# A change to a kernel

A Trainium2 kernel in raw Bass. Each change is traced through the code before it is run; then its result is given, and at the end why.

## The inputs

The reference program's inputs, by name, type and shape:

~~~text
x: float32 [6250, 128]
src: int32 [200000]
dst: int32 [200000]
L0_gnn_kernel: float32 [256, 128]
L0_gnn_bias: float32 [128]
L1_gnn_Wq: float32 [128, 128]
L1_gnn_bq: float32 [128]
L1_gnn_Wk: float32 [128, 128]
L1_gnn_bk: float32 [128]
L1_gnn_Wv: float32 [128, 128]
L1_gnn_bv: float32 [128]
L1_gnn_gamma: float32 [128]
L1_gnn_beta: float32 [128]
~~~

## The kernel

This version passes the check below. Parts that the changes do not touch are left out, as marked.

~~~python
from contextlib import ExitStack
import numpy as np
import concourse.bass as bass
from concourse import mybir
P = 128
FP32 = mybir.dt.float32
BF16 = mybir.dt.bfloat16
FP16 = mybir.dt.float16
I32 = mybir.dt.int32
ALU = mybir.AluOpType
ACT = mybir.ActivationFunctionType
AX = mybir.AxisListType
N_NODES = 6250
N_EDGES = 200000
D = 128
HEADS = 8
HEAD_DIM = D // HEADS
W = D + HEADS
# ... lines 19 to 26 left out
CHUNKS = -(-COLS // T)
# ... lines 28 to 37 left out
G = 3
# ... lines 39 to 47 left out
GSEMS = 18
# ... lines 49 to 54 left out
TILES = (N_EDGES + BINS * (P - 1)) // P
# ... lines 56 to 59 left out
GROUPS = -(-TILES // G)
TT = 13
SLOT_TILES = TT * P
assert GROUPS * G <= SLOT_TILES and slot_tiles(0) + 1 <= P
assert SLOT_TILES - N_EDGES // P <= P
REGS = 24
RING1 = 12
LANES = 2
LAG1 = 4
NT = 4
NODE_STEPS = -(-BINS // NT)
class Count:
    def __init__(self, sem):
        self.sem, self.n = sem, 0
    def inc(self, ins, by=1):
        ins.then_inc(self.sem, by)
        self.n += by
        return self.n
def build(nc, x, src, dst, k0, b0, wq, bq, wk, bk, wv, bv, gamma, beta, out):
# ... lines 79 to 82 left out
    def sem(name):
        return nc.semaphore(name).__enter__()
    def after(v, c, n=None):
        v.wait_ge(c.sem, c.n if n is None else n)
# ... lines 87 to 96 left out
    bank = [nc.psum_tensor(f"bank{i}", [P, 512], FP32).__enter__() for i in range(8)]
    ident = sb("ident", [P, P], FP32)
# ... lines 99 to 101 left out
    stats = sb("stats", [P, BINS, 6], FP32)
# ... lines 103 to 108 left out
    acc = sb("acc", [P, BINS, W], FP32)
# ... lines 110 to 119 left out
    earlier = sbp(sorting, "earlier", [P, P], FP16)
# ... lines 121 to 156 left out
    with ExitStack() as phase:
# ... lines 158 to 267 left out
        s_g = [sem(f"s_g{i}") for i in range(GSEMS)]
# ... lines 269 to 281 left out
        step0 = [sum(len(pieces(tiles_of(i), PB)) for i in range(k)) for k in range(CHUNKS + 1)]
        bins_of = pieces(BINS, RB)
        share = lambda i, n: bins_of[i * RANK_GROUPS // n:(i + 1) * RANK_GROUPS // n] if i < n else []
        group0 = [sum(groups0(i) for i in range(k)) for k in range(CHUNKS + 1)]
        tile0 = [sum(slot_tiles(i) for i in range(k)) for k in range(CHUNKS + 1)]
        added = [sum(cuts0(i) for i in range(k)) + g * G for k in range(CHUNKS) for g in range(groups0(k))]
        lots_of = lambda k: pieces(slot_tiles(k), GLOT)
        lot0 = [sum(len(lots_of(i)) for i in range(k)) for k in range(CHUNKS + 1)]
        lot_size = [b - a for k in range(CHUNKS) for a, b in lots_of(k)]
        arrived = lambda n: 16 * sum(lot_size[n % GSEMS:n + 1:GSEMS])
# ... lines 292 to 300 left out
        first_ranks = [(4 + i, bins_of[a:b]) for i, (a, b) in enumerate(pieces(RANK_GROUPS, 3))]
        beside = list(range(4 + len(first_ranks), 8 + len(first_ranks)))
        NEXT = beside[-1] + 1
        assert NEXT + step0[1] >= PAIRS + 5
# ... lines 305 to 308 left out
        with nc.Block() as block:
# ... lines 310 to 389 left out
            def _(g):
# ... lines 391 to 394 left out
                c_pool.inc(g.memset(ident[:, :], 0.0))
                c_pool.inc(g.memset(ones_b[:, :], 1.0))
                after(g, c_pool)
                c_pool.inc(g.affine_select(out=ident[:, :], in_=ident[:, :], compare_op=ALU.not_equal,
# ... lines 399 to 402 left out
                c_pool.inc(g.memset(acc[:, :, D:W0], 1.0))
# ... lines 404 to 408 left out
                assert c_pool.n == CONSTS
# ... lines 410 to 432 left out
                assert c_pool.n == WITH_B0
# ... lines 434 to 452 left out
                c.inc(g.tensor_copy(identb[:, :], ident[:, :]))
# ... lines 454 to 475 left out
                for k in range(CHUNKS):
                    g.wait_ge(s_dst, k + 1)
                    for m, (a, b) in enumerate(lots_of(k)):
# ... lines 479 to 482 left out
                        for t in range(a, b):
                            g.indirect_dma_start(out=got[:, (tile0[k] + t) % RING0, :], out_offset=None, in_=hk_d,
                                                 in_offset=bass.IndirectOffsetOnAxis(dst0[:, k % 2, t:t + 1], 0))\
                             .then_inc(s_g[(lot0[k] + m) % GSEMS], 16)
# ... lines 487 to 490 left out
                for i, (a, b) in enumerate(quads):
# ... lines 492 to 497 left out
            def _(v):
# ... lines 499 to 507 left out
                def payloads(a, b):
                    c.inc(v.tensor_scalar(out=tmp_i[:, a:b], in0=dst_e[:, a:b], scalar1=10, scalar2=None,
                                          op0=ALU.arith_shift_right))
                    c.inc(v.tensor_scalar(out=src_i[:, a:b], in0=src_i[:, a:b], scalar1=8.0, scalar2=8.0,
                                          op0=ALU.mult, op1=ALU.add))
# ... lines 513 to 515 left out
                    c.inc(v.tensor_tensor(out=halves[:, a:b, 1], in0=src_i[:, a:b], in1=tmp_i[:, a:b], op=ALU.add))
# ... lines 517 to 544 left out
                def bases(k):
# ... lines 546 to 550 left out
                    v.tensor_scalar(out=base_i[:, 0:m], in0=bank[2][0:BINS, 0:m], scalar1=lbs[:, k:k + 1],
                                    scalar2=None, op0=ALU.add).then_inc(s_pread, 1)
# ... lines 553 to 571 left out
                def digits(k, beside=()):
# ... lines 573 to 581 left out
                    c.inc(v.tensor_scalar(out=pos_i[:, 0:m], in0=pos[:, 0:m], scalar1=float(-BIG), scalar2=None,
                                          op0=ALU.add))
# ... lines 584 to 609 left out
                def values(q):
                    k, a, b = steps[q]
                    if a % OB == 0:
                        payloads_by_block(q)
                    if q >= 2:
                        v.wait_ge(s_plc, q - 1)
                    v.tensor_tensor(out=oh_t[:, q % 2, 0:b - a, :],
                                    in0=lanes_at.unsqueeze(1).to_broadcast([P, b - a, P]),
                                    in1=dig[:, 0, a:b].unsqueeze(2).to_broadcast([P, b - a, P]),
                                    op=ALU.is_equal).then_inc(s_val, 1)
                    shape = [P, BLK, JS, b - a]
                    v.tensor_tensor(
                        out=val[:, q % 2, :, :, 0:b - a],
                        in0=by_block[:, :, a % OB:a % OB + b - a].unsqueeze(2).to_broadcast(shape),
                        in1=oh_j[:, :, a:b].unsqueeze(1).to_broadcast(shape), op=ALU.mult).then_inc(s_val, 1)
                def slots(k):
                    v.wait_ge(s_low, k + 1)
                    after(v, c)
                    v.scalar_tensor_tensor(out=vv[:, :], in0=bank[4][:, P:2 * P], scalar=1024.0, in1=low[:, :],
                                           op0=ALU.mult, op1=ALU.add).then_inc(s_v, 1)
# ... lines 630 to 634 left out
                def incidences(k):
                    after(v, c)
                    c.inc(v.tensor_scalar(out=te_i[:, :], in0=lb[:, k, 1:BINS], scalar1=float(P - 1), scalar2=None,
                                          op0=ALU.add))
# ... lines 639 to 647 left out
                    c.inc(v.tensor_scalar(out=te[:, :], in0=te_i[:, :], scalar1=-1.0, scalar2=0.0,
                                          op0=ALU.add, op1=ALU.max))
# ... lines 650 to 665 left out
                    c.inc(v.tensor_reduce(out=cuts[:, :], in_=cmp[:, :, :], axis=AX.X, op=ALU.add))
                    after(v, c)
                    c.inc(v.tensor_scalar(out=lohi[:, :], in0=cuts[:, :], scalar1=tcol[:, 0:1], scalar2=None,
                                          op0=ALU.add))
# ... lines 670 to 676 left out
                def runs(k):
# ... lines 678 to 687 left out
                    v.tensor_tensor(out=run_row[:, k % 2, 1, :], in0=cum[0:1, :], in1=bin_at[0:1, :], op=ALU.add)\
                     .then_inc(s_runs, 1)
                    v.wait_ge(s_runs, k + 1)
                    c.inc(v.tensor_tensor(out=cum[:, :], in0=cum[:, :], in1=nb[:, :], op=ALU.add))
                def rows_of_slots(k):
                    v.wait_ge(s_vTs, k + 1)
                    v.wait_ge(s_bins, k + 1)
                    c.inc(v.tensor_scalar(out=binT[:, :, :].rearrange("p w j -> p (w j)"), in0=bank[2][:, 384:384 + P],
                                          scalar1=tcol_less[:, 0:1], scalar2=256.0, op0=ALU.add, op1=ALU.mult))
# ... lines 697 to 703 left out
                def cut_rows(k):
# ... lines 705 to 707 left out
                    c.inc(v.tensor_scalar(out=slot_f[:, :], in0=bank[2][0:1, 192:192 + INC],
                                          scalar1=float(tile0[k] % RING0), scalar2=None, op0=ALU.add))
# ... lines 710 to 715 left out
                def add(k, g):
# ... lines 717 to 725 left out
                    for i in range(members(k, g)):
                        if u or i:
                            v.wait_ge(s_a0, added[u] + i)
                        o = acc[:, bass.ds(regs[0][(i0 + i) % REGS], 1), 0:W0].rearrange("p a b -> p (a b)")
                        v.tensor_tensor(out=o, in0=o, in1=total0(u)[:, i * W0:(i + 1) * W0], op=ALU.add)\
                         .then_inc(s_a0, 1)
                def split_rest(u):
# ... lines 733 to 736 left out
                    v.scalar_tensor_tensor(out=rest[:, u % 4, 0:m, :], in0=acc[:, 2 * u:2 * u + m, 0:D], scalar=0.5,
# ... lines 738 to 742 left out
                def bin_tables():
                    v.wait_ge(s_rank, RANK_GROUPS * CHUNKS)
                    after(v, c)
                    v.tensor_tensor(out=end_row[:, :], in0=cum[0:1, :], in1=bin_at[0:1, :], op=ALU.add)\
                     .then_inc(s_ends, 1)
                    c.inc(v.tensor_scalar(out=tl_i[:, :], in0=cum[:, :], scalar1=float(P - 1), scalar2=None,
                                          op0=ALU.add))
# ... lines 750 to 756 left out
                    c.inc(v.tensor_tensor_scan(out=tend[:, :], data0=ones_t[:, :], data1=tl[:, :], initial=0.0,
                                               op0=ALU.mult, op1=ALU.add))
                    c.inc(v.tensor_scalar(out=step_b[:, :], in0=tl[:, :], scalar1=-1.0, scalar2=float(CAPT),
                                          op0=ALU.mult, op1=ALU.add))
# ... lines 761 to 765 left out
                    c.inc(v.tensor_reduce(out=bt_f[:, :], in_=reach[:, :, 0:BINS - 1], axis=AX.X, op=ALU.add))
# ... lines 767 to 771 left out
                    c.inc(v.tensor_reduce(out=moved[:, :], in_=reach[:, :, :], axis=AX.X, op=ALU.add))
                    after(v, c)
                    v.tensor_tensor(out=nat_row[:, :], in0=moved[:, :], in1=tile_id[:, :], op=ALU.add)\
                     .then_inc(s_nrow, 1)
                def normalise(i):
                    n0, n1 = x_lots[i]
                    v.wait_ge(s_x[i], 32 if n1 == BINS else 16)
                    for n in range(n0, n1):
                        c.inc(v.bn_stats(out=stats[:, n, :], in_=xs0[:, n, :]))
                    after(v, c)
                    for n in range(n0, n1):
                        c.inc(v.bn_aggr(out=mv[:, n, :], in_=stats[:, n, :]))
                    after(v, c)
                    v.tensor_scalar(out=rstd[:, n0:n1], in0=mv[:, n0:n1, 1], scalar1=1e-5, scalar2=None, op0=ALU.add)\
                     .then_inc(s_var0, 1)
                def scale(i):
                    n0, n1 = x_lots[i]
                    v.wait_ge(s_root0, i + 1)
                    c.inc(v.reciprocal(out=rstd[:, n0:n1], in_=rstd[:, n0:n1]))
                    after(v, c)
                    v.scalar_tensor_tensor(out=nbias[:, n0:n1], in0=mv[:, n0:n1, 0], scalar=-1.0, in1=rstd[:, n0:n1],
                                           op0=ALU.mult, op1=ALU.mult).then_inc(s_ln0, 1)
# ... lines 794 to 804 left out
                scale(0)
# ... lines 806 to 808 left out
                scale(1)
                pair(3)
                normalise(2)
                scale(2)
# ... lines 813 to 820 left out
                values(0)
                for i in range(step0[1]):
                    if i + 1 < step0[1]:
                        values(i + 1)
# ... lines 825 to 841 left out
                values(step0[1])
                groups = [(i, g) for i in range(CHUNKS) for g in range(groups0(i))]
                for k in range(1, CHUNKS + 1):
                    n = len(pieces(tiles_of(k), PB)) if k < CHUNKS else 0
                    for g in range(turn_groups(k)):
                        if g < groups0(k - 1) and group0[k - 1] + g >= LAG0:
                            add(*groups[group0[k - 1] + g - LAG0])
                        for i in step_at(g, n):
                            if i and k + 1 < CHUNKS:
                                ranks(k + 1, share(i - 1, n - 1))
                            if i < n - 1:
                                values(step0[k] + i + 1)
                            elif k + 1 < CHUNKS:
                                digits(k + 1)
                                values(step0[k] + i + 1)
# ... lines 857 to 874 left out
                for k, g in groups[-LAG0:]:
                    add(k, g)
            @block.tensor
            def _(t):
# ... lines 879 to 932 left out
                def turn(k):
                    t.wait_ge(s_v, k + 1)
                    t.wait_ge(s_pread, min(k + 3, CHUNKS) if k else 1)
                    t.transpose(bank[2][:, 256:256 + P], vv[:, :], ident[:, :]).then_inc(s_vt, 1)
                def cut(k):
                    t.wait_ge(s_inc, k + 1)
                    t.matmul(bank[2][:, 0:INC], binT[:, :, :].rearrange("p w j -> p (w j)"), pick[:, :],
                             start=True, stop=False)
                    t.matmul(bank[2][:, 0:INC], rT[:, :], pick[:, :], start=False, stop=True)
                    t.matmul(bank[2][0:1, 192:192 + INC], tcol_b[:, :], pick[:, :], start=True, stop=True)\
                     .then_inc(s_x0, 1)
                regs = {}
                def sums(k, g):
# ... lines 946 to 962 left out
                    if m < len(lots_of(k)):
                        n = lot0[k] + m
                        t.wait_ge(s_g[n % GSEMS], arrived(n))
# ... lines 966 to 975 left out
                def pair(u):
                    if u < PAIRS:
# ... lines 978 to 980 left out
                        for i in range(len(nodes(u))):
                            ins = t.transpose(bank[5 + u % 2 * 2][:, i * P:(i + 1) * P], hn[:, u % 2, i, :], ident[:, :])
# ... lines 983 to 994 left out
                for i in range(3):
                    ins = t.transpose(bank[7][:, i * P:(i + 1) * P], wn[:, i, :], ident[:, :])
# ... lines 997 to 1015 left out
                cut(0)
# ... lines 1017 to 1023 left out
                for k in range(1, CHUNKS + 1):
                    n = len(pieces(tiles_of(k), PB)) if k < CHUNKS else 0
                    for g in range(turn_groups(k)):
# ... lines 1027 to 1042 left out
                        if n and g == stage_at(n, 2):
                            cut(k)
            @block.scalar
            def _(a):
                def counts_down(k):
# ... lines 1048 to 1050 left out
                    a.activation(cnt_b[0:m, :], bank[2][0:m, 0:BINS], ACT.Copy).then_inc(s_cntb, 1)
                def low_half(k):
                    a.wait_ge(s_plc, step0[k + 1])
                    a.wait_ge(s_v, k)
                    a.activation(low[:, :], bank[4][:, 0:P], ACT.Copy).then_inc(s_low, 1)
                def keep(k):
# ... lines 1057 to 1059 left out
                    a.activation(vT[:, k, :].rearrange("p (j w) -> p w j", w=BLK),
                                 bank[2][:, 256:256 + P].rearrange("p (w j) -> p w j", j=JS), ACT.Copy).then_inc(s_vTs, 1)
                def hot(k, g):
# ... lines 1063 to 1067 left out
                    for i in range(members(k, g)):
                        n = g * G + i
                        ins = a.activation(away[:, u % 2, i, :], iota1[:, :], ACT.Abs, scale=1.0,
# ... lines 1071 to 1075 left out
                    a.activation(oh0[:, u % OHR, :, :], away[:, u % 2, :, :], ACT.Relu, scale=-1.0, bias=1.0)\
                     .then_inc(s_oh0, 1)
                def pair(u):
                    if u < PAIRS:
                        if u >= 2:
                            a.wait_ge(s_tr0, u - 1)
                        for i, n in enumerate(nodes(u)):
                            ins = a.activation(hn[:, u % 2, i, :], xs0[:, n, :], ACT.Relu, scale=rstd[:, n:n + 1],
                                               bias=nbias[:, n:n + 1])
                        ins.then_inc(s_hn, 1)
                    if 0 <= u - 1 < PAIRS:
# ... lines 1087 to 1091 left out
                        a.activation(hT[:, w % 2, 0:m, :],
                                     bank[5 + w % 2 * 2][:, 0:m * P].rearrange("p (a b) -> p a b", b=P),
                                     ACT.Copy).then_inc(s_hT0, 1)
                    if 0 <= u - 2 < PAIRS:
# ... lines 1096 to 1102 left out
                        a.activation(own_s[:, w % OWN, 0:m, :], own, ACT.Copy).then_inc(s_oc, 1)
                        if 2 * w % LOT == 0 and 2 * w >= 2 * LOT:
                            a.wait_ge(s_hkw, 16 * (2 * w // LOT - 1))
                        a.activation(acc[:, 2 * w:2 * w + m, 0:D], hk, ACT.Copy, scale=2.0)
                        a.activation(hk3[:, 2 * w % (2 * LOT):2 * w % (2 * LOT) + m, 0:D], hk, ACT.Copy)\
                         .then_inc(s_hi, 1)
                    if 0 <= u - 4 < PAIRS:
# ... lines 1110 to 1112 left out
                        a.activation(hk3[:, 2 * w % (2 * LOT):2 * w % (2 * LOT) + m, D:2 * D],
                                     rest[:, w % 4, 0:m, :], ACT.Copy).then_inc(s_mid, 1)
# ... lines 1115 to 1118 left out
                a.dma_start(k0_s[:, :, :], k0.rearrange("(t p) f -> p t f", p=P)).then_inc(s_wl, 16)
                a.dma_start(b0_b[:, :], b0.rearrange("(a n) -> a n", a=1).to_broadcast([P, D])).then_inc(s_wl, 16)
                for i, w in enumerate((wq, wk, wv)):
# ... lines 1122 to 1134 left out
                a.activation(wT[:, :, :], bank[7][:, 0:3 * P].rearrange("p (a b) -> p a b", b=P), ACT.Copy)\
# ... lines 1136 to 1167 left out
    hs = sb("hs", [P, BINS, D], FP32)
# ... lines 1169 to 1176 left out
    nt = lambda k: min(NT, BINS - k * NT)
    cut = lambda k: slice(k * NT, k * NT + nt(k))
    with ExitStack() as phase:
        rc = sbp(phase, "rc", [P, BINS], FP32)
        upd = sbp(phase, "upd", [P, 2, NT, D], FP32)
        eps = sbp(phase, "eps", [P, 1], FP32)
        none = sbp(phase, "none", [P, NT], FP32)
        hT1 = sbp(phase, "hT1", [P, 2, NT * P], FP32)
        new_kv = sbp(phase, "new_kv", [P, 4, NT, 2 * D], FP32)
# ... lines 1186 to 1195 left out
        x_pieces = [(0, 1), (1, 3), (3, 6), (6, 9), (9, NODE_STEPS)]
# ... lines 1197 to 1213 left out
        with nc.Block() as block:
            @block.vector
            def _(v):
                c = Count(sem("s_v4"))
                def update(k):
                    m = nt(k)
                    for i, (p, q) in enumerate(x_pieces):
                        if k == p:
                            v.wait_ge(s_x2[i], 32 if q < NODE_STEPS else 48)
                    for i in range(m):
                        n = k * NT + i
                        ins = v.scalar_tensor_tensor(out=upd[:, k % 2, i, :], in0=acc[:, n, 0:D],
                                                     scalar=rc[:, n:n + 1], in1=hs[:, n, :],
                                                     op0=ALU.mult, op1=ALU.add)
                    ins.then_inc(s_x1, 1)
                    v.wait_ge(s_x1, k + 1)
                    c.inc(v.scalar_tensor_tensor(out=xs[:, cut(k), :], in0=upd[:, k % 2, 0:m, :], scalar=0.0,
                                                 in1=xs[:, cut(k), :], op0=ALU.max, op1=ALU.add))
                    after(v, c)
                    for n in range(k * NT, k * NT + m):
                        c.inc(v.bn_stats(out=stats[:, n, :], in_=xs[:, n, :]))
                    after(v, c)
                    for n in range(k * NT, k * NT + m):
                        ins = v.bn_aggr(out=mv[:, n, :], in_=stats[:, n, :])
                    ins.then_inc(s_var1, 1)
                def scale(k):
                    v.wait_ge(s_root1, k + 1)
                    c.inc(v.reciprocal(out=rstd[:, cut(k)], in_=rstd[:, cut(k)]))
                    c.inc(v.tensor_tensor(out=nbias[:, cut(k)], in0=none[:, 0:nt(k)], in1=mv[:, cut(k), 0],
                                          op=ALU.subtract))
                    after(v, c)
                    v.tensor_tensor(out=nbias[:, cut(k)], in0=nbias[:, cut(k)], in1=rstd[:, cut(k)], op=ALU.mult)\
                     .then_inc(s_ln1, 1)
# ... lines 1247 to 1265 left out
                c.inc(v.reciprocal(out=rc[:, :], in_=acc[:, :, D]))
                after(v, c)
                for i, (a, b) in enumerate(quads):
# ... lines 1269 to 1275 left out
                for k in range(NODE_STEPS + 1):
                    for lag, stage in ((0, update), (1, scale)):
                        if 0 <= k - lag < NODE_STEPS:
# ... lines 1279 to 1281 left out
            def _(g):
                c = Count(sem("s_gmid"))
                def clear(k):
                    g.wait_ge(s_x1, k + 1)
                    c.inc(g.memset(acc[:, cut(k), 0:D], 0.0))
                    c.inc(g.memset(acc[:, cut(k), D:W], 1e-8))
# ... lines 1288 to 1313 left out
                def plus_beta(k):
                    g.wait_ge(s_h1, k + 1)
                    c.inc(g.tensor_tensor(out=xs[:, cut(k), :], in0=xs[:, cut(k), :],
                                          in1=bet[:, :].unsqueeze(1).to_broadcast([P, nt(k), D]), op=ALU.add))
                bias_rows()
                for k in range(NODE_STEPS + 3):
                    for lag, stage in ((0, clear), (3, plus_beta)):
                        if 0 <= k - lag < NODE_STEPS:
# ... lines 1322 to 1324 left out
            def _(t):
                def turn(k):
# ... lines 1327 to 1329 left out
                    for i in range(nt(k)):
                        ins = t.transpose(bank[k % 2][:, i * P:(i + 1) * P], hs[:, k * NT + i, :], ident[:, :])
                    ins.then_inc(s_t1, 1)
                def project(k):
                    t.wait_ge(s_e1, k + 1)
                    for i in range(nt(k)):
                        n = k * NT + i
# ... lines 1337 to 1340 left out
                        t.matmul(bank[2 + n % 6][:, 0:3 * D], hT1[:, k % 2, i * P:(i + 1) * P],
                                 wT[:, :, :].rearrange("p a b -> p (a b)"), start=True, stop=False)
                        t.matmul(bank[2 + n % 6][:, 0:3 * D], pick_b[:, :], b_rows[:, :, :].rearrange("p a b -> p (a b)"),
                                 start=False, stop=True).then_inc(s_mm1, 1)
                for i, (a, b) in enumerate(quads):
                    t.wait_ge(s_nat[i], 16 * (b - a))
                    for j in range(a, b):
                        ins = t.transpose(bank[2 + i][:, (j - a) * P:(j - a + 1) * P], nat[:, j, :], ident[:, :])
                    ins.then_inc(s_natT, 1)
                for k in range(NODE_STEPS + 1):
                    if k < NODE_STEPS:
                        turn(k)
                    if k:
                        project(k - 1)
            @block.scalar
            def _(a):
                def root(k):
                    a.wait_ge(s_var1, k + 1)
                    a.activation(rstd[:, cut(k)], mv[:, cut(k), 1], ACT.Sqrt, bias=eps[:, 0:1]).then_inc(s_root1, 1)
                def normal(k):
                    a.wait_ge(s_ln1, k + 1)
                    for n in range(k * NT, k * NT + nt(k)):
                        ins = a.activation(hs[:, n, :], xs[:, n, :], ACT.Relu, scale=rstd[:, n:n + 1],
                                           bias=nbias[:, n:n + 1])
                    ins.then_inc(s_h1, 1)
                def copy_h(k):
                    m = nt(k) * P
                    a.wait_ge(s_t1, k + 1)
                    if k >= 2:
                        a.wait_ge(s_mm1, (k - 1) * NT)
                    a.activation(hT1[:, k % 2, 0:m], bank[k % 2][:, 0:m], ACT.Copy).then_inc(s_e1, 1)
                def take(k):
                    if k >= 4:
                        a.wait_ge(s_kvw[k % 4], 16 * (k // 4))
                    for i in range(nt(k)):
                        n = k * NT + i
                        a.wait_ge(s_mm1, n + 1)
                        a.activation(new_kv[:, k % 4, i, :], bank[2 + n % 6][:, D:3 * D], ACT.Copy)
                        a.activation(qs[:, n, :], bank[2 + n % 6][:, 0:D], ACT.Copy).then_inc(s_qkv, 1)
                for k in range(NODE_STEPS + 3):
                    for lag, stage in ((0, root), (1, normal), (3, take), (1, copy_h)):
                        if 0 <= k - lag < NODE_STEPS:
                            stage(k - lag)
            @block.sync
            def _(sp):
                head = (BINS - 1) * P
                whole = x[0:head, :].rearrange("(n p) f -> p n f", p=P)
                for i, (p, q) in enumerate(x_pieces):
                    n0, n1 = p * NT, min(q * NT, BINS - 1)
                    sp.dma_start(xs[:, n0:n1, :], whole[:, n0:n1, :]).then_inc(s_x2[i], 16)
                    n1 = min(q * NT, BINS)
                    sp.dma_start(hs[:, n0:n1, :], own_view[:, n0:n1, :]).then_inc(s_x2[i], 16)
                    if i == 0:
                        for t, b in ((bqkv[:, 0, :], bq), (bqkv[:, 1, :], bk), (bqkv[:, 2, :], bv),
                                     (gam[:, :], gamma), (bet[:, :], beta)):
                            sp.dma_start(t, b.rearrange("(a n) -> a n", a=1).to_broadcast([P, D]))\
                              .then_inc(s_wl2, 16)
                sp.wait_ge(s_lane, 1)
                sp.dma_start(lane_d.rearrange("(c p s) -> p c s", p=P, s=P), lane_n[:, :, :]).then_inc(s_bin, 16)
                sp.wait_ge(s_xpad2, 1)
                sp.dma_start(xs[0:LAST_NODES, BINS - 1, :], x[head:N_NODES, :]).then_inc(s_x2[-1], 16)
                sp.dma_start(bin_row[:, :], bin_d.rearrange("(a n) -> a n", a=1)).then_inc(s_bin, 16)
                kv_view = kv_d.rearrange("(n p) f -> p n f", p=P)
                for k in range(NODE_STEPS):
                    sp.wait_ge(s_qkv, k * NT + nt(k))
                    sp.dma_start(kv_view[:, cut(k), :], new_kv[:, k % 4, 0:nt(k), :])\
                      .then_inc(s_kvw[k % 4], 16)
                sp.wait_ge(s_bin, 32)
                for i in range(4):
                    sp.wait_ge(s_kvw[i], 16 * len(range(i, NODE_STEPS, 4)))
    by_head = lambda t: t.rearrange("p n (h d) -> p n h d", d=HEAD_DIM)
    with ExitStack() as phase:
        kv = sbp(phase, "kv", [P, RING1, G, 2 * D], FP32)
        oh_f = sbp(phase, "oh_f", [P, 8, G, P], FP32)
        ohT = sbp(phase, "ohT", [P, 4, G * P], FP32)
        lane_r = sbp(phase, "lane_r", [P, LANES, 2, G * P], BF16)
        off = sbp(phase, "off", [P, 2, G * P], BF16)
        s_lr = [sem(f"s_lr{i}") for i in range(LANES)]
        s_off = sem("s_off")
        prod = sbp(phase, "prod", [P, 2, G, D], FP32)
# ... lines 1421 to 1427 stand in the diff
        s_prod = sem("s_prod")
        s_att = sem("s_att")
        s_exp = sem("s_exp")
        s_wgh = sem("s_wgh")
        s_s = sem("s_s")
        s_a1 = sem("s_a1")
        FEW = -(-(N_EDGES // P) // G) - 2
        assert FEW % 3 == 0
        queries_at = lambda u: 1 + (u % 3 if u < FEW else (u - FEW) % 2)
        totals_at = lambda u: (0, 4, 5)[u % 3] if u < FEW else (0, 4)[(u - FEW) % 2]
        one_before = lambda u: u - 3 if u < FEW + 2 else u - 2
        total = lambda u: bank[totals_at(u)]
# ... lines 1440 to 1457 stand in the diff
        s_root2 = sem("s_root2")
        s_fin = sem("s_fin")
        s_out = sem("s_out")
        weight = bank[6][:, 0:G * HEADS].rearrange("p (g h) -> p g h", h=HEADS)
        with nc.Block() as block:
            @block.sync
            def _(sp):
                for w in range(-(-GROUPS // 2)):
                    if w >= LANES:
                        sp.wait_ge(s_off, 2 * (w - LANES + 1))
                    lanes = lane_d[2 * w * G * P:2 * (w + 1) * G * P].rearrange("(a n) -> a n", a=1)
                    sp.dma_start(lane_r[:, w % LANES, :, :].rearrange("p a b -> p (a b)"),
                                 lanes.to_broadcast([P, 2 * G * P])).then_inc(s_lr[w % LANES], 16)
                body = out[0:(BINS - 1) * P, :].rearrange("(n p) f -> p n f", p=P)
                for k in range(NODE_STEPS):
                    sp.wait_ge(s_fin, 2 * (k + 1))
                    if k < NODE_STEPS - 1:
                        sp.dma_start(body[:, cut(k), :], acc[:, cut(k), 0:D]).then_inc(s_out, 16)
                sp.dma_start(out[(BINS - 1) * P:N_NODES, :], acc[0:LAST_NODES, BINS - 1, 0:D]).then_inc(s_out, 16)
                sp.wait_ge(s_out, 16 * NODE_STEPS)
            @block.gpsimd
            def _(g):
                for u in range(GROUPS):
                    r = u % RING1
                    if u >= RING1:
                        g.wait_ge(s_wgh, u - RING1 + 1)
                    for i in range(G):
# ... lines 1485 to 1491 stand in the diff
                                    in1=gam[:, :].unsqueeze(1).to_broadcast([P, nt(k), D]), op=ALU.mult)\
                     .then_inc(s_fin, 1)
                    g.wait_ge(s_fin, 2 * k + 1)
                    g.tensor_tensor(out=acc[:, cut(k), 0:D], in0=acc[:, cut(k), 0:D], in1=xs[:, cut(k), :],
                                    op=ALU.add).then_inc(s_fin, 1)
            @block.vector
            def _(v):
                def hot(u):
                    if u >= 8:
                        v.wait_ge(s_s, u - 7)
                    shape = [P, G, P]
                    v.tensor_tensor(out=oh_f[:, u % 8, :, :],
                                    in0=bank[7][:, 0:P].unsqueeze(1).to_broadcast(shape),
                                    in1=r1[:, u * G:u * G + G].unsqueeze(2).to_broadcast(shape),
# ... lines 1506 to 1512 stand in the diff
                def reduce(u):
                    v.wait_ge(s_prod, u + 1)
                    if u >= 2:
                        v.wait_ge(s_exp, u - 1)
                    return c.inc(v.tensor_reduce(out=att[:, u % 2, :, :], in_=by_head(prod[:, u % 2, :, :]),
                                                 axis=AX.X, op=ALU.add))
                def clip(u, reduced):
                    lim = 10.0 * HEAD_DIM ** 0.5
                    after(v, c, reduced)
                    v.tensor_scalar(out=att[:, u % 2, :, :], in0=att[:, u % 2, :, :], scalar1=-lim, scalar2=lim,
                                    op0=ALU.max, op1=ALU.min).then_inc(s_att, 1)
                def weigh(u):
                    v.wait_ge(s_exp, u + 1)
                    if u >= 4:
                        v.wait_ge(s_s, u - 3)
                    v.tensor_tensor(out=by_head(wv_s[:, u % 4, :, 0:D]),
                                    in0=by_head(kv[:, u % RING1, :, D:2 * D]),
                                    in1=weight.unsqueeze(3).to_broadcast([P, G, HEADS, HEAD_DIM]),
                                    op=ALU.mult).then_inc(s_wgh, 1)
                regs = {}
                def add(u, i):
                    s = u * G + i
                    if s % REGS == 0:
                        n = min(REGS, GROUPS * G - s)
                        _, regs[0] = nc.values_load_multi_w_load_instructions(
                            bin_row[0:1, s:s + n], engines=[mybir.EngineType.DVE], min_val=0,
                            max_val=BINS - 1, skip_runtime_bounds_check_because="a count of 48 comparisons")
                    if i == 0:
                        v.wait_ge(s_s, u + 1)
                    v.wait_ge(s_a1, s)
                    o = acc[:, bass.ds(regs[0][s % REGS], 1), :].rearrange("p a b -> p (a b)")
                    v.tensor_tensor(out=o, in0=o, in1=total(u)[:, i * W:(i + 1) * W], op=ALU.add)\
                     .then_inc(s_a1, 1)
                def inverse_sums(k):
                    v.wait_ge(s_a1, complete[k])
# ... lines 1548 to 1563 stand in the diff
                    for n in range(k * NT, k * NT + nt(k)):
                        ins = v.bn_aggr(out=mv[:, n, :], in_=stats[:, n, :])
                    ins.then_inc(s_var2, 1)
                def scale(j):
                    v.wait_ge(s_root2, j + 1)
                    c.inc(v.reciprocal(out=inverse(j), in_=deviation(j)))
                    c.inc(v.reciprocal(out=rstd[:, in_lot(j)], in_=deviation(j)))
                    after(v, c)
                    v.scalar_tensor_tensor(out=nbias[:, in_lot(j)], in0=mv[:, in_lot(j), 0], scalar=-1.0,
# ... lines 1573 to 1611 stand in the diff
                def distance(u):
                    w = u // 2
                    a.wait_ge(s_lr[w % LANES], 16 * (w // LANES + 1))
                    a.activation(off[:, u % 2, :], lane_r[:, w % LANES, u % 2, :], ACT.Abs, scale=1.0,
                                 bias=my_lane[:, 0:1]).then_inc(s_off, 1)
                def own_lane(u):
                    a.wait_ge(s_off, u + 1)
                    if u >= 4:
                        a.wait_ge(s_q, u - 3)
                    a.activation(ohT[:, u % 4, :], off[:, u % 2, :], ACT.Relu, scale=-1.0, bias=1.0).then_inc(s_oT, 1)
                def expo(u):
                    a.wait_ge(s_att, u + 1)
                    if u >= 1:
                        a.wait_ge(s_wgh, u)
                    if u >= 4:
                        a.wait_ge(s_s, u - 3)
                    a.activation(wv_s[:, u % 4, :, D:W], att[:, u % 2, :, :], ACT.Exp,
                                 scale=float(HEAD_DIM) ** -0.5)
                    a.activation(weight, att[:, u % 2, :, :], ACT.Exp, scale=float(HEAD_DIM) ** -0.5)\
                     .then_inc(s_exp, 1)
# ... lines 1632 to 1643 stand in the diff
                    else:
                        a.wait_ge(s_a1, FEW * G)
                    a.wait_ge(s_var2, lots2[j][1])
                    a.activation(deviation(j), mv[:, in_lot(j), 1], ACT.Sqrt, bias=eps[:, 0:1]).then_inc(s_root2, 1)
                def normal(j, k):
                    a.wait_ge(s_ln2, j + 1)
                    for n in range(k * NT, k * NT + nt(k)):
# ... lines 1651 to 1675 stand in the diff
                def queries(u):
                    s = u * G
                    if s % REGS == 0:
                        n = min(REGS, GROUPS * G - s)
                        _, regs[0] = nc.values_load_multi_w_load_instructions(
                            bin_row[0:1, s:s + n], engines=[mybir.EngineType.PE], min_val=0,
                            max_val=BINS - 1, skip_runtime_bounds_check_because="a count of 48 comparisons")
                    rows = [qs[:, bass.ds(regs[0][(s + i) % REGS], 1), :].rearrange("p a b -> p (a b)") for i in range(G)]
                    for row in rows:
                        t.lower_ap(row)
                    t.wait_ge(s_oT, u + 1)
                    if u >= 3:
                        t.wait_ge(s_prod, one_before(u) + 1)
                    for i in range(G):
                        ins = t.matmul(bank[queries_at(u)][:, i * D:(i + 1) * D], ohT[:, u % 4, i * P:(i + 1) * P], rows[i],
                                       start=True, stop=True)
                    ins.then_inc(s_q, 1)
                def sums(u):
                    t.wait_ge(s_wgh, u + 1)
                    t.wait_ge(s_o1, u + 1)
                    if u >= 3:
                        t.wait_ge(s_a1, (one_before(u) + 1) * G)
                    for i in range(G):
                        ins = t.matmul(total(u)[:, i * W:(i + 1) * W], oh_f[:, u % 8, i, :],
                                       wv_s[:, u % 4, i, :], start=True, stop=True)
# ... lines 1701 to 1713 stand in the diff
    import concourse.bacc as bacc
    from concourse.bass_utils import run_bass_kernel_spmd
    nc = bacc.Bacc("TRN2", target_bir_lowering=False, num_devices=1)
    arrays, args = {}, []
    for name in _INS:
        a = np.ascontiguousarray(inputs[name])
        arrays[f"in_{name}"] = a
        args.append(nc.dram_tensor(f"in_{name}", a.shape, mybir.dt.from_np(a.dtype), kind="ExternalInput").ap())
    out = nc.dram_tensor("out", (N_NODES, D), FP32, kind="ExternalOutput").ap()
    build(nc, *args, out)
    r = run_bass_kernel_spmd(nc, [arrays], core_ids=[0])
    return r.results[0]["out"]
~~~

## The check

Each version is built for the chip and then run in the instruction-level simulator with its race detector on. The run must end, and the outputs must be finite and agree with the reference within bounds. A version can fail by a data race, a semaphore race, a deadlock, NaN or inf, wrong values, a read of memory that it has not written, or a refusal by the build. The simulator fills memory that was never written with NaN and refuses most reads of bytes that still belong to an earlier tile. The race detector takes semaphore waits and drains, with what follows from them, as order. Queue order serves between TensorE's matmuls and transposes, except in the row-tile case below; on another engine it does not order a compute instruction's write after an earlier compute instruction's read, whatever the distance. It also counts as data races, when nothing orders them, two engines on one PSUM bank and 32-partition quadrant, reads included; two matmuls from different row tiles of one tiling mode into one bank and quadrant; and two Pool instructions in which different Q7 cores both read or both write the same 16 partitions, the cores being counted from each operand's start partition. A wait on an engine's compute instruction covers its earlier compute instructions. Most reads of SBUF or PSUM bytes last written under another tensor's name are refused, padding included.

## Change 1, to the kernel above

~~~diff
--- before.py
+++ after.py
@@ -1421,7 +1421,7 @@
         att = sbp(phase, "att", [P, 2, G, HEADS], FP32)
         wv_s = sbp(phase, "wv_s", [P, 4, G, W], FP32)
         s_i1 = sem("s_i1")
-        s_gk = [sem(f"s_gk{i}") for i in range(RING1)]
+        before_1 = [16 * sum(lot_size[i::GSEMS]) for i in range(RING1)]
         s_o1 = sem("s_o1")
         s_oT = sem("s_oT")
         s_q = sem("s_q")
@@ -1440,18 +1440,19 @@
         complete = [(N_EDGES + min((k + 1) * NT, BINS) * (P - 1)) // P for k in range(NODE_STEPS)]
         end_at = [(complete[k] - 1) // G + LAG1 for k in range(NODE_STEPS)]
         assert end_at[0] - LAG1 > FEW + 1 and complete[-1] == TILES
-        lots2 = [(0, 3), (3, 6), (6, 9), (9, 11), (11, 12), (12, 13)]
+        lots2 = [(0, 3), (3, 6), (6, 9), (9, 11), (11, 13)]
         assert lots2[-1][1] == NODE_STEPS
         in_lot = lambda j: slice(lots2[j][0] * NT, min(lots2[j][1] * NT, BINS))
         eps = sbp(phase, "eps2", [P, 1], FP32)
         rw = lambda k: bank[7][:, P + k % 2 * NT * HEADS:P + (k % 2 * NT + nt(k)) * HEADS]\
             .rearrange("p (n h) -> p n h", h=HEADS)
-        own_rows = lambda k: bank[3][:, 0:nt(k) * D].rearrange("p (n f) -> p n f", f=D)
+        with_own = lambda k: bank[3][:, 0:nt(k) * D].rearrange("p (n f) -> p n f", f=D)
         deviation = lambda j: bank[5][:, in_lot(j)]
         inverse = lambda j: bank[5][:, P + in_lot(j).start:P + in_lot(j).stop]
         s_own = sem("s_own2")
         c = Count(sem("s_v5"))
-        summed = {}
+        averaged = {}
+        s_kept = sem("s_kept2")
         s_ln2 = sem("s_ln2")
         s_z = sem("s_z")
         s_var2 = sem("s_var2")
@@ -1485,7 +1486,7 @@
                         t = u * G + i
                         g.indirect_dma_start(out=kv[:, r, i, :], out_offset=None, in_=kv_d,
                                              in_offset=bass.IndirectOffsetOnAxis(dst_i[:, t:t + 1], 0))\
-                         .then_inc(s_gk[r], 16)
+                         .then_inc(s_g[r], 16)
                 for k in range(NODE_STEPS):
                     g.wait_ge(s_z, k + 1)
                     g.tensor_tensor(out=acc[:, cut(k), 0:D], in0=acc[:, cut(k), 0:D],
@@ -1506,7 +1507,7 @@
                                     op=ALU.is_equal).then_inc(s_o1, 1)
                 def product(u):
                     v.wait_ge(s_q, u + 1)
-                    v.wait_ge(s_gk[u % RING1], 16 * G * (u // RING1 + 1))
+                    v.wait_ge(s_g[u % RING1], before_1[u % RING1] + 16 * G * (u // RING1 + 1))
                     v.tensor_tensor(out=prod[:, u % 2, :, :],
                                     in0=bank[queries_at(u)][:, 0:G * D].rearrange("p (g f) -> p g f", f=D),
                                     in1=kv[:, u % RING1, :, 0:D], op=ALU.mult).then_inc(s_prod, 1)
@@ -1548,16 +1549,11 @@
                     c.inc(v.reciprocal(out=rw(k), in_=acc[:, cut(k), D:W]))
                 def mean(k):
                     after(v, c)
-                    c.inc(v.tensor_tensor(
+                    averaged[k] = c.inc(v.tensor_tensor(
                         out=by_head(acc[:, cut(k), 0:D]), in0=by_head(acc[:, cut(k), 0:D]),
                         in1=rw(k).unsqueeze(3).to_broadcast([P, nt(k), HEADS, HEAD_DIM]), op=ALU.mult))
-                def with_own(k):
-                    after(v, c)
-                    v.wait_ge(s_own, k + 1)
-                    summed[k] = c.inc(v.tensor_tensor(out=acc[:, cut(k), 0:D], in0=acc[:, cut(k), 0:D],
-                                                      in1=own_rows(k), op=ALU.add))
                 def statistics(k):
-                    after(v, c)
+                    v.wait_ge(s_kept, k + 1)
                     for n in range(k * NT, k * NT + nt(k)):
                         c.inc(v.bn_stats(out=stats[:, n, :], in_=acc[:, n, 0:D]))
                     after(v, c)
@@ -1573,39 +1569,37 @@
                                            in1=inverse(j), op0=ALU.mult, op1=ALU.mult).then_inc(s_ln2, 1)
                 def end_pieces(u):
                     for j, (k0, k1) in enumerate(lots2):
-                        if end_at[k1 - 1] + 1 == u and end_at[k1 - 1] < end_at[-1]:
+                        if end_at[k1 - 1] + 2 == u:
                             scale(j)
+                    for k in range(NODE_STEPS):
+                        if end_at[k] + 1 == u:
+                            statistics(k)
                     for k in range(NODE_STEPS):
                         if end_at[k] == u:
                             inverse_sums(k)
                             mean(k)
-                            if k == NODE_STEPS - 1:
-                                scale(len(lots2) - 2)
-                            with_own(k)
-                            statistics(k)
                 v.memset(eps[:, :], 1e-6)
                 v.wait_ge(s_i1, 1)
                 for u in range(5):
                     hot(u)
-                for u in range(GROUPS + LAG1):
+                for u in range(GROUPS + LAG1 + 2):
                     if u < GROUPS:
                         product(u)
-                    if u >= LAG1:
+                    if LAG1 <= u < GROUPS + LAG1:
                         add(u - LAG1, 0)
                     if u < GROUPS:
                         reduced = reduce(u)
-                    if u >= LAG1:
+                    if LAG1 <= u < GROUPS + LAG1:
                         add(u - LAG1, 1)
                     if u < GROUPS:
                         clip(u, reduced)
-                    if u >= LAG1:
+                    if LAG1 <= u < GROUPS + LAG1:
                         add(u - LAG1, 2)
                     if 1 <= u <= GROUPS:
                         weigh(u - 1)
                     if u + 5 < GROUPS:
                         hot(u + 5)
                     end_pieces(u)
-                scale(len(lots2) - 1)
             @block.scalar
             def _(a):
                 a.activation(bank[7][:, 0:P], iota1[:, :], ACT.Copy).then_inc(s_i1, 1)
@@ -1632,12 +1626,9 @@
                 for u in range(4):
                     distance(u)
                     own_lane(u)
-                def copy_own(k):
-                    if k:
-                        after(a, c, summed[k - 1])
-                    else:
-                        a.wait_ge(s_prod, FEW)
-                    a.activation(own_rows(k), hs[:, cut(k), :], ACT.Copy).then_inc(s_own, 1)
+                def keep_sum(k):
+                    a.wait_ge(s_own, k + 1)
+                    a.activation(acc[:, cut(k), 0:D], with_own(k), ACT.Copy).then_inc(s_kept, 1)
                 def root(j):
                     if j:
                         a.wait_ge(s_ln2, j)
@@ -1651,25 +1642,24 @@
                         ins = a.activation(acc[:, n, 0:D], acc[:, n, 0:D], ACT.Identity, scale=rstd[:, n:n + 1],
                                            bias=nbias[:, n:n + 1])
                     ins.then_inc(s_z, 1)
-                copies = {k: max(end_at[k] - 1, end_at[k - 1] if k else 0) for k in range(NODE_STEPS)}
-                roots = {j: end_at[k1 - 1] for j, (k0, k1) in enumerate(lots2)}
+                roots = {j: end_at[k1 - 1] + 1 for j, (k0, k1) in enumerate(lots2)}
                 normals = {k: (j, roots[j] + 2 + k - k0) for j, (k0, k1) in enumerate(lots2) for k in range(k0, k1)}
-                for u in range(GROUPS + LAG1 + 4):
+                for u in range(GROUPS + LAG1 + 5):
                     if u + 4 < GROUPS:
                         distance(u + 4)
                         own_lane(u + 4)
                     if u < GROUPS:
                         expo(u)
                     for k in range(NODE_STEPS):
-                        if copies[k] == u:
-                            copy_own(k)
+                        if end_at[k] + 1 == u:
+                            keep_sum(k)
                     for j in range(len(lots2)):
                         if roots[j] == u:
                             root(j)
                     for k, (j, when) in normals.items():
                         if when == u:
                             normal(j, k)
-                assert max(when for j, when in normals.values()) < GROUPS + LAG1 + 4
+                assert max(when for j, when in normals.values()) < GROUPS + LAG1 + 5
             @block.tensor
             def _(t):
                 regs = {}
@@ -1701,13 +1691,26 @@
                     ins.then_inc(s_s, 1)
                 for u in range(3):
                     queries(u)
-                for u in range(GROUPS + 2):
+                def add_own(k):
+                    after(t, c, averaged[k])
+                    if k:
+                        t.wait_ge(s_kept, k)
+                    else:
+                        t.wait_ge(s_prod, FEW)
+                    o = bank[3][:, 0:nt(k) * D]
+                    t.matmul(o, ident[:, :], acc[:, cut(k), 0:D], start=True, stop=False)
+                    t.matmul(o, ident[:, :], hs[:, cut(k), :].rearrange("p n f -> p (n f)"), start=False, stop=True)\
+                     .then_inc(s_own, 1)
+                for u in range(GROUPS + LAG1):
                     if u + 3 < FEW:
                         queries(u + 3)
-                    if u >= 2:
+                    if 2 <= u < GROUPS + 2:
                         sums(u - 2)
                     if FEW <= u + 3 < GROUPS:
                         queries(u + 3)
+                    for k in range(NODE_STEPS):
+                        if end_at[k] == u:
+                            add_own(k)
 _INS = ['x', 'src', 'dst', 'L0_gnn_kernel', 'L0_gnn_bias', 'L1_gnn_Wq', 'L1_gnn_bq', 'L1_gnn_Wk',
         'L1_gnn_bk', 'L1_gnn_Wv', 'L1_gnn_bv', 'L1_gnn_gamma', 'L1_gnn_beta']
 def kernel(**inputs):
~~~

### Trace

**Step 1. Hunks.**
- Semaphores: `s_gk` (12) goes; `before_1` comes, from `lot_size` and `GSEMS`.
- Setup: `lots2` merges its last two lots; `own_rows` becomes `with_own` (bank 3); `summed` becomes `averaged`; `s_kept` is new.
- Pool and `product`: increments and waits on `s_g[r]`.
- Vector: `mean` records its count, the old `with_own(k)` add goes, `statistics` waits on `s_kept`; `end_pieces` is reordered and the loop lengthened by two.
- Scalar: `copy_own` becomes `keep_sum` (bank 3 to `acc`); `roots` move one later; loop bound +5.
- Tensor: `add_own` is two matmuls into bank 3; the loop runs to `GROUPS + LAG1`.

**Step 2. Constants.** BINS is 49, NODE_STEPS 13, and nt(12) is 1. TILES = 206223 // 128 = 1611, GROUPS = 537. FEW = 521 - 2 = 519, divisible by 3. `complete` runs 1566, 1570, 1574, ..., 1606, 1610, 1611. `end_at` is 525, 527, 528, 529, 531, 532, 533, 535, 536, 537, 539, 540, 540.

**Step 3. Can the reused `s_g` be met early?** In layer 0 each lot adds 16 per tile to `s_g[(lot0[k] + m) % GSEMS]`, so semaphore i ends at 16 * sum(lot_size[i::18]), which is `before_1[i]`. The tensor engine waits `arrived(n)`, whose slice ends at n; for the last lot on a semaphore that equals the full total. RING1 = 12 stays below 18. For u = 0 the wait is before + 48, meaning all three gathers; for u = 12 it is before + 96. Group u + 12 is issued only after `s_wgh` reaches u + 1, and weigh(u) follows product(u), so its increments cannot fill in for group u. A missing trailing wait or a clear would be in left-out lines; the printed lines show none. Values stay in the low thousands.

**Step 4. Names.** The vector function `with_own` is removed, so nothing shadows the lambda used by `keep_sum`. `summed`, `own_rows`, `copies` and `s_gk` have no printed reader left. `averaged[k]` is filled while the vector block is traced, and the tensor block follows it, so the lookup succeeds.

**Step 5. Is `add_own` legal?** Stationary `ident` is [128,128] FP32, the moving operand is `acc[:, cut(k), 0:D]` = [128,4,128] with row step 136, and the output is 512 fp32 columns. The Trainium skill's tensor page allows 128×512 moving for all dtypes, and 512 fp32 is one PSUM bank. The moving operand has two free dims and the output one; the element counts agree at 512, or 128 for k = 12. Whether the builder wants equal ranks is not visible; the operand pattern itself is ordinary. The `hs` rearrangement is contiguous. `start=True` then `start=False` over the same columns gives mean + hs, the old sum, in the only group open in bank 3.

**Step 6. Does the contraction spread NaN?** The identity product now sums over partitions, so a NaN in padding rows 106 to 127 of bin 48 would reach every row. For `hs`: `queries` already contracts `qs` over lanes, and `qs` comes from `hs` padding rows, so a NaN there would already multiply by 0 into results that passed. For `acc`: `clear` writes 0.0 and 1e-8 on all partitions, the adds bring finite sums, and the reciprocal of at least 1e-8 is finite. No NaN source appears. `ident` is filled on Pool in the first block and `turn` of layer 1 still reads it, so it is alive under its name.

**Step 7. Bank 3 users.** Queries use bank 3 for u % 3 == 2 below FEW; the last is u = 518. product(518) raises `s_prod` to 519, which `add_own(0)` awaits. From 519 on queries use banks 1 and 2. `add_own(k)` awaits `s_kept >= k`, so keep_sum(k-1) has finished reading; `keep_sum(k)` awaits `s_own >= k + 1`, on the second matmul. Thus tensor and scalar alternate.

**Step 8. Order on `acc`.** Vector mean(k) precedes the tensor read by `averaged[k]`; the tensor read precedes the scalar overwrite by `s_own`; that precedes bn_stats by `s_kept`. `normal` overwrites after `s_ln2`, which follows bn_stats and bn_aggr. Later adds touch bins not yet complete: `inverse_sums` keeps its `s_a1` wait.

**Step 9. Removed vector waits.** Did `after(v, c)` in the old add and statistics protect `rw` (two slices of bank 7)? inverse_sums(k) overwrites what mean(k-2) read. At u = 540, statistics(10) comes first and awaits `s_kept` 11, which implies mean(10) finished; mean(11) has its own `after`. For k = 2 at 528, statistics(0) at 526 did likewise. `stats` slots are per node, and the bn_stats to bn_aggr wait stays.

**Step 10. Deadlock, first trip.** Tensor 525: sums(523) needs add(521), in vector 525; queries(528) needs product(526) in vector 526, before its end pieces. add_own(0) needs mean(0), vector 525. Vector 526 before statistics(0): hot(531) needs sums(523), already issued; weigh(525) needs expo(525). Scalar 526: expo(526) needs clip(526) and weigh(525), both ahead of statistics(0); then keep_sum(0). No cycle.

**Step 11. Middle trip, consecutive ends.** Tensor 527: queries(530) needs product(528), before statistics(1) in vector 528; add_own(1) needs `s_kept` 1 from scalar 526. Scalar 528 runs keep_sum(1) after expo(528). Vector 528 then does statistics(1) and mean(2). At 529 root(0) follows keep_sum(2) and needs statistics(2); scale(0) at 530 follows. normal(0) is at 531.

**Step 12. Last trips.** Vector 540: statistics(10), mean(11), mean(12). Tensor 540, its last iteration: add_own(11), then add_own(12) awaiting `s_kept` 12 from keep_sum(11). Scalar 541: keep_sum(11), keep_sum(12), then root(4), which needs `s_ln2` 4 and `s_var2` 13. Vector 541: scale(3) first, served by root(3) at scalar 540; then statistics(11) and (12). Vector 542, the last trip, runs scale(4). The normals for k = 11 and 12 come at 543 and 544, below 546, so the assert holds, and `s_z` rises in node order (at 543, k = 10 comes before 11).

**Step 13. Bank 5.** root(0) awaits `s_a1` at FEW * G, after the last total there (u = 518). Each later root awaits the prior `s_ln2`, whose instruction is the last bank 5 reader of scale(j-1). Merged columns 44:49 and 172:177 fit.

**Step 14. Weighing.** No fault was found. The riskiest new access is the tensor write of bank 3 against the scalar read, closed by `t.wait_ge(s_kept, k)`, and, for the first, against the vector's product read, closed by `t.wait_ge(s_prod, FEW)`. Residual doubt lies in the builder's view of a two-free-dim moving operand and in unseen uses of `s_g`. The forecast is a pass.

Verdict before the run: it passes the check (chance of passing: 83 in 100).

### Result

The version passed the check. It also gave the right result on a Trainium2 chip.

## Why change 1 passed

A near version failed with a data race:

~~~text
PsumBankConflict: PSUM bank conflict (core 0): Activation READ(bank3) and the earlier DVE READ(bank3) both use PSUM bank 3, partitions 0-31, and nothing orders them: the earlier instruction is DVE instruction #8265 and engine Activation is only synchronized with DVE instructions through #8260.
Prior Instruction I-131134 : DVE BNStats out=[dt.float32@stats_set+18:[[294, 128], [1, 6]]] in=[dt.float32@bank3_set+384:[[512, 128], [1, 128]]]  update:S[s_v5]++1
Current Instruction I-137141 : ACT Activation wait:S[s_own2]>=1 out=[dt.float32@acc_set:[[6664, 128], [136, 4], [1, 128]]] in=[dt.float32@bank3_set:[[512, 128], [1, 512]], 0, 1, 0] func=ActivationFunctionType.Copy  update:S[s_kept2]++1
~~~

From that version to this one:

~~~diff
--- before.py
+++ after.py
@@ -1554,7 +1554,7 @@
                         in1=rw(k).unsqueeze(3).to_broadcast([P, nt(k), HEADS, HEAD_DIM]), op=ALU.mult))
                 def statistics(k):
-                    v.wait_ge(s_own, k + 1)
-                    for n in range(nt(k)):
-                        c.inc(v.bn_stats(out=stats[:, k * NT + n, :], in_=with_own(k)[:, n, :]))
+                    v.wait_ge(s_kept, k + 1)
+                    for n in range(k * NT, k * NT + nt(k)):
+                        c.inc(v.bn_stats(out=stats[:, n, :], in_=acc[:, n, 0:D]))
                     after(v, c)
                     for n in range(k * NT, k * NT + nt(k)):
@@ -1695,5 +1695,4 @@
                     after(t, c, averaged[k])
                     if k:
-                        t.wait_ge(s_var2, k)
                         t.wait_ge(s_kept, k)
                     else:
~~~

The weak place is bank 3 once the queries have left it. `add_own` writes it by matmul and `keep_sum` copies it to `acc`, so a third user needs its own order.

In the near version `statistics(k)` waited `s_own` at k + 1 and read `with_own(k)`. `keep_sum(k)` waits for that same value and reads the same bank. One event released both engines and nothing ordered them against each other. The message names this pair: a DVE BNStats reading at bank offset 384, the fourth node of k = 0, and the ACT Copy with `s_own2]>=1`. Activation was synchronized with DVE only through #8260, and the reader was #8265.

Here `v.wait_ge(s_kept, k + 1)` holds the statistics until the copy is done, and they read `acc[:, n, 0:D]`, so DVE no longer reads the sum in bank 3. With that reader gone, `add_own` needs no `s_var2` wait: `t.wait_ge(s_kept, k)` covers the only remaining reader, and `s_prod` at `FEW` covers the older product reads.

The deciding rule, that two reads by different engines of one bank and quadrant conflict, stands in the message and in the Trainium skill's PSUM page, which says reads against reads raise `PSUM_COLLISION`. The chip run gave the right result.

The trace in hindsight. The forecast was right. Step 7, with step 8, decided it: tensor and scalar alternate on bank 3 through `s_own` and `s_kept`, `s_prod` at 519 clears the last product read, and `s_kept` puts bn_stats after the copy. The result settles step 5's doubt about the moving operand with two free dims, which the build accepted. Step 3 read the layer 0 increments of `s_g` in printed lines, but could not see whether left-out lines use or clear those semaphores; the pass raised no fault there.

To carry over. When a matmul result in one PSUM bank gains a second consumer engine, check that the two readers are ordered against each other, not merely both after the write, because the PSUM page counts two reads of one bank and quadrant as a collision.
